# Vision transformer tower: multi-level patch embedding, attention, routed and shared experts

A Trainium2 kernel in raw Bass, and a series of changes to it. Each change is traced through the code, then its result is given.

Each engine runs its own queue inside one `nc.Block()`, and named semaphores order the queues. The tensor engine builds patch tokens at three levels, and `fuse` projects them into regions of the PSUM tensor `bank`; the scalar engine's `copy_h` moves these into `h` and counts `h_in`. The vector engine then takes row moments and normalizes, and attention runs image by image: `project_q`, `project_k` and `project_v` feed `scores`, `turn_probs`, `values` and `project_out`, reusing the eight banks. Many products are formed from a high part and a remainder (`xt_hi`, `xt_lo`) to keep precision. A shared expert and eight routed experts follow; their weights are loaded from the sync queue, and `add_rows` on the gpsimd queue adds the routed results into `out`.

## The inputs

The reference program's inputs, by name, type and shape:

~~~text
x: float32 [4, 3, 64, 64]
L0_tok_W0: float32 [64, 48]
L0_tok_b0: float32 [64]
L0_tok_W1: float32 [64, 192]
L0_tok_b1: float32 [64]
L0_tok_W2: float32 [64, 768]
L0_tok_b2: float32 [64]
L0_tok_Wf: float32 [192, 192]
L0_tok_bf: float32 [192]
L0_tok_idx0: int32 [4096]
L0_tok_idx1: int32 [1024]
L0_tok_idx2: int32 [256]
L0_attn_W_qkv: float32 [2304, 192]
L0_attn_W_out: float32 [192, 768]
L0_ffn_Wr: float32 [192, 8]
L0_ffn_w1: float32 [8, 192, 768]
L0_ffn_w3: float32 [8, 192, 768]
L0_ffn_w2: float32 [8, 768, 192]
L0_ffn_s1: float32 [192, 768]
L0_ffn_s3: float32 [192, 768]
L0_ffn_s2: float32 [768, 192]
~~~

## The kernel

This version passes the check below. Parts that the changes do not touch are left out, as marked.

~~~python
from contextlib import ExitStack
import numpy as np
import concourse.bass as bass
from concourse import mybir
ALU = mybir.AluOpType
ACT = mybir.ActivationFunctionType
AX = mybir.AxisListType
F32 = mybir.dt.float32
F32R = mybir.dt.float32r
I32 = mybir.dt.int32
P = 128
B = 4
CH = 3
GP = 16
EMB = 64
N1, C1 = 1024, 12
N2, C2 = 256, 48
X12 = 8 * B * C1 + 2 * B * C2
TOK = 256
N = B * TOK
NT = N // P
D = 192
KC = 2
TAIL = D - P
DW = P + 2 * TAIL
PLANES = 3
HEADS = 12
DH = 64
INNER = HEADS * DH
PAIRS = HEADS // 2
LOGIT_GAIN = 8.0
EXPERTS = 8
FF = 768
FM = FF // P
CAP = 320
CT = (P, P, CAP - 2 * P)
SLOTS = EXPERTS * CAP
DROPPED = 8192.0
SHARED_CHUNK = 512
RSQRT_START = float(0x5F3759DF)
RW = DW + 2
INIT_ROWS = 5
TRASH = N
LN_EPS = 1e-5
W13 = 2 * FF
def vit_tower(nc, ins, out):
    with ExitStack() as ctx:
        def sem(name):
            return ctx.enter_context(nc.semaphore(name))
        def sb(name, shape, dt=F32, where=ctx):
            return where.enter_context(nc.sbuf_tensor(name, shape, dt))
        slots_in = nc.dram_tensor("slots_in", [SLOTS, RW], F32, kind="Internal").ap()
        bank = ctx.enter_context(nc.psum_tensor("bank", [P, 8, 512], F32))
# ... lines 54 to 168 left out
        tok_copied = sem("tok_copied")
        fused = sem("fused")
        h_in = sem("h_in")
        wq_split = sem("wq_split")
        early_zeroed = sem("early_zeroed")
# ... lines 174 to 208 left out
        sct_copied = sem("sct_copied")
        sc_lo_ready = sem("sc_lo_ready")
        rank_rows = sem("rank_rows")
        rank_read = sem("rank_read")
        slot_ready = sem("slot_ready")
        gu_done = sem("gu_done")
        gate_ready = sem("gate_ready")
        hid_ready = sem("hid_ready")
        xdt_done = sem("xdt_done")
        xd_hi_ready = sem("xd_hi_ready")
        xd_lo_ready = sem("xd_lo_ready")
        ye_done = sem("ye_done")
        ye_copied = sem("ye_copied")
        ys_done = sem("ys_done")
        ys_read = sem("ys_read")
        onehot = we[:].rearrange("p a c n -> p (a c n)")
        STEPS = ["t2", "o2", "i2_0", "i2_1", "t1", "o1", "t0_0", "a_0", "t0_1", "a_1"]
        STEP = {s: i + 1 for i, s in enumerate(STEPS)}
        FUSED_AT = (((2, 0), (2, 1), (3, 0), (3, 1)), ((0, 0), (1, 0), (7, 0), (7, 1)))
        NPRE = 6
        X2_BANK = (6, 7, 6, 1)
        MSTEPS = [(c, m) for c in range(N // SHARED_CHUNK) for m in range(FM)]
        GROUPS = [(k, g) for k in range(2) for g in range(NT // 4)]
        block = ctx.enter_context(nc.Block())
        @block.sync
        def _(sp):
            sp.dma_start(idx0[:], ins["idx0"]).then_inc(idx_in, 16)
            sp.dma_start(idx12[:], ins["idx12"].broadcast_to((P, N1 + N2))).then_inc(idx12_in, 16)
            sp.dma_start(patch_no[:], ins["patch_no"]).then_inc(idx12_in, 16)
            sp.dma_start(x12[:], ins["x12"]).then_inc(x12_in, 16)
            raw_qkv = raw[:].rearrange("p a c -> p (a c)")[:, 0:KC * 3 * INNER]
            for dst, src in ((ident, "ident"), (w2t, "w2t"), (w1t, "w1t"), (w0t, "w0t"), (i1m, "i1m"), (i2m, "i2m"),
                             (bcat, "bcat"), (wft, "wft"), (tri, "tri"), (iota8, "iota8"), (token_no, "token_no"),
                             (trash_no, "trash_no")):
                sp.dma_start(dst[:], ins[src]).then_inc(consts_in, 16)
            sp.dma_start(wr_raw[:], ins["wr"]).then_inc(wr_in, 16)
            sp.dma_start(raw_qkv, ins["wqkv"]).then_inc(wqkv_in, 16)
            sp.dma_start(wo[:], ins["wo"]).then_inc(wo_in, 16)
            sp.wait_ge(g0_in[1], 16 * GP)
            sp.dma_start(w2s[:], ins["w2"][EXPERTS]).then_inc(w2s_in, 16)
            for e in range(2):
                sp.dma_start(w2e[:, e], ins["w2"][e]).then_inc(w2e_in[e], 16)
            sp.wait_ge(empty_ready, 2)
            rows = slots_in.rearrange("(q p r) d -> q p (r d)", p=P, r=INIT_ROWS)
            for q in range(SLOTS // (P * INIT_ROWS)):
                sp.dma_start(rows[q], empty[:].rearrange("p r d -> p (r d)")).then_inc(slots_empty, 16)
            sp.dma_start(out[TRASH:TRASH + CAP].rearrange("(p r) d -> p r d", r=INIT_ROWS),
                         empty[0:CAP // INIT_ROWS, :, 0:D]).then_inc(out_base, 16)
            sp.wait_ge(wq_split, 2)
            sp.dma_start(raw[:, 0], ins["w13"][EXPERTS]).then_inc(raw_in[0], 16)
            sp.dma_start(raw[:, 1], ins["w13"][0]).then_inc(raw_in[1], 16)
            sp.wait_ge(raw_split, 1)
            sp.dma_start(raw[:, 0], ins["w13"][1]).then_inc(raw_in[0], 16)
            sp.wait_ge(scattered, 16 * 2 * NT)
            def load_slots(e, par):
                full = slots_in[bass.ds(e * CAP, 2 * P), :].rearrange("(t p) d -> p t d", p=P)
                sp.dma_start(xd[:, par, 0:2, :], full).then_inc(xd_in[par], 16)
                sp.dma_start(xd[0:CT[2], par, 2, :], slots_in[bass.ds(e * CAP + 2 * P, CT[2]), :]).then_inc(xd_in[par], 16)
            def load_up(e, par):
                sp.wait_ge(raw_split, e + 2)
                sp.dma_start(raw[:, 1 - par], ins["w13"][bass.ds(e + 2, 1)].rearrange("o p c -> (o p) c")).then_inc(raw_in[1 - par], 16)
            def load_down(e, par):
                sp.wait_ge(ye_done, 3 * e + 3)
                sp.dma_start(w2e[:, par], ins["w2"][bass.ds(e + 2, 1)].rearrange("o p m d -> (o p) m d")).then_inc(w2e_in[par], 16)
# ... lines 273 to 293 left out
        def _(pool):
            nc.gpsimd.memset(empty[:], 0.0).then_inc(empty_ready, 1)
            pool.wait_ge(idx_in, 16)
            for half in range(2):
                for g in range(GP):
                    c = half * GP + g
                    nc.gpsimd.indirect_dma_start(out=g0[:, half, g, :], out_offset=None, in_=ins["x0"],
                                                 in_offset=bass.IndirectOffsetOnAxis(ap=idx0[:, c:c + 1], axis=0)).then_inc(g0_in[half], 16)
            def split(n, dst):
                src = raw[:, n % 2]
                pool.wait_ge(raw_in[n % 2], 16 * (n // 2 + 1))
                nc.gpsimd.tensor_scalar(dst[:, 0:2].rearrange("p c n -> p (c n)"), src, 1.0, 0.0, ALU.mult, ALU.add).then_inc(pool_hi, 1)
                pool.wait_ge(pool_hi, n + 1)
                nc.gpsimd.tensor_tensor(dst[:, 2], src[:, 0:W13], dst[:, 0].bitcast(F32), ALU.subtract).then_inc(pool_lo, 1)
                pool.wait_ge(pool_lo, n + 1)
                nc.gpsimd.tensor_tensor(dst[TAIL:P, 1], src[TAIL:P, W13:2 * W13], dst[TAIL:P, 1].bitcast(F32), ALU.subtract).then_inc(raw_split, 1)
                pool.wait_ge(raw_split, n + 1)
            pool.wait_ge(g0_in[0], 16 * GP)
            pool.wait_ge(g0_in[1], 16 * GP)
            split(0, ws[:])
            pool.wait_ge(picked, 3)
# ... lines 315 to 329 left out
            def add_rows(e, par, before=None):
                if before is not None:
                    pool.wait_ge(added[1 - par], before)
                for s, rows in enumerate(CT):
                    pool.wait_ge(ye_copied, 3 * e + s + 1)
                    pool.sem_inc(reg_waited, 1)
                    nc.gpsimd.indirect_dma_start(out=out, out_offset=bass.IndirectOffsetOnAxis(ap=wn[0:rows, par, s, 1:2].bitcast(I32), axis=0),
                                                 in_=ye[0:rows, par, s, :], in_offset=None,
                                                 compute_op=ALU.add).then_inc(added[par], 16)
            def next_hi(e, par, landed):
                pool.wait_ge(raw_in[1 - par], 16 * landed)
                pool.wait_ge(gu_done, len(MSTEPS) + FM * e + FM)
                pool.sem_inc(reg_waited, 1)
                nc.gpsimd.tensor_scalar(we[:, par, 0:2].rearrange("p c n -> p (c n)"), raw[:, 1 - par], 1.0, 0.0, ALU.mult, ALU.add).then_inc(pool_hi, 1)
# ... lines 344 to 357 left out
        def _(pe):
            mm = nc.tensor.matmul
            def product(dst, w, x_hi, x_lo):
                mm(dst, w[:, 2], x_hi[:, 0], start=True, stop=False)
                mm(dst, w[:, 0], x_lo[:, 0], start=False, stop=False)
                mm(dst, w[:, 1], x_lo[:, 1], start=False, stop=False)
                mm(dst, w[:, 1], x_hi[:, 1], start=False, stop=False)
                return mm(dst, w[:, 0], x_hi[:, 0], start=False, stop=True)
            def product_by_token(dst, x_hi, x_lo, w):
                mm(dst, x_hi[:, 0], w[:, 2], start=True, stop=False)
                mm(dst, x_lo[:, 0], w[:, 0], start=False, stop=False)
                mm(dst, x_lo[:, 1], w[:, 1], start=False, stop=False)
                mm(dst, x_hi[:, 1], w[:, 1], start=False, stop=False)
                return mm(dst, x_hi[:, 0], w[:, 0], start=False, stop=True)
            pe.wait_ge(x12_split, 2)
            pe.wait_ge(picks, 1)
            for q in range(2):
                for i, part in enumerate((x12_lo, x12_hi)):
                    for k in range(2):
                        at = 8 * B * C1 + (k * B + 2 * q) * C2
                        t = mm(bank[0:2 * C2, 6, q * N2:(q + 1) * N2], part[:, at:at + 2 * C2], onehot[:, 8 * N1 + k * N2:8 * N1 + (k + 1) * N2],
                               start=(i == 0 and k == 0), stop=(i == 1 and k == 1))
            t.then_inc(picked, 1)
# ... lines 381 to 392 left out
            for g in range(8):
                t = mm(bank[0:EMB, 2, 0:EMB], x2t[:, g].rearrange("p b t -> p (b t)"), w2t[:, g], start=(g == 0), stop=(g == 7))
            t.then_inc(pe_tok, 1)
            pe.wait_ge(tok_copied, STEP["o2"])
            for half in range(2):
                mm(bank[0:EMB, 6 + half, :], o2s[:], i2m[:, half], start=True, stop=True).then_inc(pe_tok, 1)
            pe.wait_ge(picks, 2)
            for half in range(2):
                for i, part in enumerate((x12_lo, x12_hi)):
                    for k in range(8):
                        t = mm(bank[0:B * C1, 4 + half, :], part[:, k * B * C1:(k + 1) * B * C1],
                               onehot[:, k * N1 + half * 512:k * N1 + (half + 1) * 512], start=(i == 0 and k == 0), stop=(i == 1 and k == 7))
                t.then_inc(picked, 1)
# ... lines 406 to 415 left out
            for q in range(2):
                for c in range(2):
                    t = mm(bank[:, 3, q * EMB:(q + 1) * EMB], x1t[:, c, 2 * q:2 * q + 2].rearrange("p b t -> p (b t)"), w1t[:, c],
                           start=(c == 0), stop=(c == 1))
            t.then_inc(pe_tok, 1)
            pe.wait_ge(tok_copied, STEP["o1"])
            for half in range(2):
                for q in range(2):
                    mm(bank[EMB:P, 4 + half, q * TOK:(q + 1) * TOK], o1s[:, q], i1m[:, half], start=True, stop=True)
            def turn_half(half):
                pe.wait_ge(grouped_0, half + 1)
                for b in range(B):
                    t = nc.tensor.transpose(bank[0:GP * CH, half, b * P:(b + 1) * P], s0[:, half, b], ident[:])
                t.then_inc(pe_tok, 1)
            def level_0(half):
                pe.wait_ge(tok_copied, STEP[f"t0_{half}"])
                mm(bank[0:EMB, 4 + half, :], w0t[:], x0t[:, half].rearrange("p b t -> p (b t)"),
                   start=True, stop=True).then_inc(pe_tok, 1)
            def fuse(half, b, done):
                at = FUSED_AT[half][b]
                dst = bank[:, at[0], at[1] * D:(at[1] + 1) * D]
                mm(dst, cat_a[:, half, b], wft[:, 0], start=True, stop=False)
                t = mm(dst, cat_b[:, half, b], wft[0:EMB + 1, 1], start=False, stop=True)
                if done:
                    t.then_inc(fused, 1)
            turn_half(0)
            level_0(0)
            pe.wait_ge(tok_copied, STEP["a_0"])
            fuse(0, 0, False)
            fuse(0, 1, True)
            turn_half(1)
            fuse(0, 2, False)
            fuse(0, 3, True)
            level_0(1)
            pe.wait_ge(tok_copied, STEP["a_1"])
            fuse(1, 0, True)
            fuse(1, 1, True)
            fuse(1, 2, False)
            fuse(1, 3, True)
            def turn_x(b):
                pe.wait_ge(xn_ready, b + 1)
                for c in range(KC):
                    for half in range(2):
                        t = nc.tensor.transpose(bank[:, 6, c * TOK + half * P:c * TOK + (half + 1) * P],
                                                xn[:, half, c * P:(c + 1) * P], ident[:])
                t.then_inc(xt_done, 1)
            def project(col):
                product(bank[:, 4, 0:TOK], wq[:, :, col:col + P], xt_hi, xt_lo).then_inc(proj_done, 1)
            def project_q(b, p, first=False):
                if not first:
                    pe.wait_ge(k_ready, PAIRS * b + p)
                if p == 0:
                    pe.wait_ge(xt_lo_ready, b + 1)
                project(p * P)
            def project_k(b, p):
                pe.wait_ge(q_ready, PAIRS * b + p + 1)
                project(INNER + p * P)
            def project_v(side, sh, bk):
                cols = slice(2 * INNER + side * (INNER // 2), 2 * INNER + (side + 1) * (INNER // 2))
                rows = slice(sh * P, (sh + 1) * P)
                product_by_token(bank[:, bk, 0:INNER // 2], xt_hi[:, :, rows], xt_lo[:, :, rows], wq[:, :, cols]).then_inc(vproj_done, 1)
            def scores(b, hd):
                u = HEADS * b + hd
                if hd % 2 == 0:
                    pe.wait_ge(q_ready, PAIRS * b + hd // 2 + 1)
                    pe.wait_ge(k_ready, PAIRS * b + hd // 2 + 1)
                if hd >= 2:
                    pe.wait_ge(exp_done, u - 1)
                for half in range(2):
                    t = mm(bank[:, hd % 2, half * TOK:(half + 1) * TOK], qt[:, hd // 2 % 2, half * P:(half + 1) * P],
                           kz[:, hd // 2 % 2, hd % 2], start=True, stop=True)
                t.then_inc(scores_done, 1)
            def turn_probs(b, hd):
                u = HEADS * b + hd
                pe.wait_ge(norm_done, u + 1)
                if hd >= 2:
                    pe.wait_ge(pt_ready, u - 1)
                for sh in range(2):
                    for half in range(2):
                        t = nc.tensor.transpose(bank[:, 2 + hd % 2, sh * TOK + half * P:sh * TOK + (half + 1) * P],
                                                prob[:, hd % 2, half, sh * P:(sh + 1) * P], ident[:])
                t.then_inc(pt_done, 1)
            def values(b, hd):
                u = HEADS * b + hd
                pe.wait_ge(pt_ready, u + 1)
                if hd == 0:
                    pe.wait_ge(v_ready, 4 * b + 2)
                if hd == HEADS // 2:
                    pe.wait_ge(v_ready, 4 * b + 4)
                if hd % 2 == 0 and hd:
                    pe.wait_ge(o_ready, PAIRS * b + hd // 2)
                rows = slice(hd % 2 * DH, (hd % 2 + 1) * DH)
                for sh in range(2):
                    t = mm(bank[rows, 5, 0:TOK], v[:, sh, hd * DH:(hd + 1) * DH], prob_t[:, hd % 2, sh],
                           start=(sh == 0), stop=(sh == 1))
                t.then_inc(pv_done, 1)
            def project_out(b, half, bk):
                pe.wait_ge(o_ready, PAIRS * b + PAIRS)
                for p in range(PAIRS):
                    t = mm(bank[:, bk, 0:D], ot[:, p, half * P:(half + 1) * P], wo[:, p], start=(p == 0), stop=(p == PAIRS - 1))
                t.then_inc(oproj_done, 1)
            turn_x(0)
            pe.wait_ge(wq_split, 2)
            pe.wait_ge(early_zeroed, 1)
            project_q(0, 0, first=True)
            pe.wait_ge(h_in, 5)
            project_v(0, 0, 7)
            project_k(0, 0)
            pe.wait_ge(xt_lo_ready, 1)
            project_v(0, 1, 6)
            project_q(0, 1)
            pe.wait_ge(wo_in, 16)
            project_k(0, 1)
            scores(0, 0)
            def image(b, last):
                for hd in range(HEADS):
                    if hd < HEADS - 1:
                        scores(b, hd + 1)
                    elif not last:
                        scores(b + 1, 0)
                    if hd < HEADS - 4:
                        (project_k if hd % 2 else project_q)(b, hd // 2 + 2)
                    elif not last:
                        (project_k if hd % 2 else project_q)(b + 1, hd // 2 - 4)
# ... lines 540 to 563 left out
            def turn_x2(q):
                pe.wait_ge(xn2_ready, 2 * q + 2)
                if q == 0:
                    pe.wait_ge(v_ready, 4 * B)
                if q == 2:
                    pe.wait_ge(x2_lo_ready, 1)
                for c in range(KC):
                    for i in range(2):
                        t = nc.tensor.transpose(bank[:, X2_BANK[q], c * TOK + i * P:c * TOK + (i + 1) * P],
                                                xs[:, 0, 2 * q + i, c * P:(c + 1) * P], ident[:])
                t.then_inc(x2t_done, 1)
            with pe.Fori(0, B - 1) as b:
                image(b, False)
            image(B - 1, True)
            def logits(tiles):
                for t in tiles:
                    rows = slice(t * P, (t + 1) * P)
                    x = product_by_token(bank[:, 0, t * EXPERTS:(t + 1) * EXPERTS], x2_hi[:, :, rows], x2_lo[:, :, rows], wr)
                return x
            def hidden(n, weights, m, x_hi, x_lo, cols, w):
                pair = 4 + 2 * (m % 2)
                if not (isinstance(n, int) and n < 2):
                    pe.wait_ge(hid_ready, n - 1)
                for half in range(2):
                    at = half * FF + m * P
                    t = product(bank[:, pair + half, 0:w], weights[:, :, at:at + P], x_hi[:, :, cols], x_lo[:, :, cols])
                t.then_inc(gu_done, 1)
            def shared_hidden(n):
                c, m = MSTEPS[n]
                hidden(n, ws, m, x2_hi, x2_lo, slice(c * SHARED_CHUNK, (c + 1) * SHARED_CHUNK), SHARED_CHUNK)
# ... lines 594 to 645 left out
            def turn_slots(e, par, first=False):
                if first:
                    pe.wait_ge(ys_read, NT)
                else:
                    pe.wait_ge(xd_lo_ready, e)
                pe.wait_ge(xd_in[par], 32 * (e // 2 + 1) if isinstance(e, int) else 32 * (e_pair[0] + 1))
                for c in range(KC):
                    for s, rows in enumerate(CT):
                        t = nc.tensor.transpose(bank[:, c, s * P:s * P + rows], xd[0:rows, par, s, c * P:(c + 1) * P],
                                                ident[0:rows, 0:rows])
                t.then_inc(xdt_done, 1)
            e_pair = [0]
            def expert(e, par, last):
                pe.wait_ge(xd_lo_ready, e + 1)
                pe.wait_ge(raw_split, e + 2)
                for m in range(FM):
                    hidden(len(MSTEPS) + FM * e + m, we[:, par], m, xd_hi, xd_lo, slice(0, CAP), CAP)
                if not last:
                    if par == 1:
# ... lines 665 to 667 left out
                pe.wait_ge(hid_ready, len(MSTEPS) + FM * e + FM)
                for s, rows in enumerate(CT):
                    if not (isinstance(e, int) and 3 * e + s < 2):
                        pe.wait_ge(ye_copied, 3 * e + s - 1)
                    for m in range(FM):
                        t = mm(bank[0:rows, 2 + (3 * par + s) % 2, 0:D], he[:, m, s * P:s * P + rows], w2e[:, par, m],
                               start=(m == 0), stop=(m == FM - 1))
                    t.then_inc(ye_done, 1)
            turn_slots(0, 0, first=True)
            e_pair_now = [0]
            expert(0, 0, False)
# ... lines 679 to 685 left out
            expert(EXPERTS - 2, 0, False)
            expert(EXPERTS - 1, 1, True)
        @block.scalar
        def _(sc):
            fn = nc.scalar.activation
            def copied(step, *ops):
                sc.wait_ge(pe_tok, STEP[step])
                for x in ops:
                    last = x()
                last.then_inc(tok_copied, 1)
            def grouped_rows(dst, src, g):
                return fn(dst.rearrange("p b (g c) -> p g b c", g=g), src.rearrange("p (g b c) -> p g b c", g=g, b=dst.shape[1]), ACT.Copy)
            sc.wait_ge(picked, 1)
            fn(x2p[:].rearrange("p q n -> p (q n)"), bank[0:2 * C2, 6, :], ACT.Copy).then_inc(picked_copied, 1)
            sc.wait_ge(turned, 1)
            for q in range(2):
                x = grouped_rows(s2g[:, 2 * q:2 * q + 2], bank[:, 7, q * 4 * C2:(q + 1) * 4 * C2], 2)
            x.then_inc(grouped, 1)
            copied("t2", lambda: fn(x2t[:].rearrange("p g b t -> p b g t"), bank[0:96, 0, :].rearrange("p (b g t) -> p b g t", b=B, g=8), ACT.Copy))
            copied("o2", lambda: fn(o2s[:], bank[0:EMB, 2, 0:EMB], ACT.Copy))
            sc.wait_ge(consts_in, 16 * 12)
            for half in range(2):
                copied(f"i2_{half}", lambda: fn(cat_b[0:EMB, half].rearrange("p b t -> p (b t)"), bank[0:EMB, 6 + half, :],
                                                ACT.Identity, bias=bcat[0:EMB, 1:2]))
            for half in range(2):
                sc.wait_ge(picked, 2 + half)
                fn(x1p[:, half * 512:(half + 1) * 512], bank[0:B * C1, 4 + half, :], ACT.Copy).then_inc(picked_copied, 1)
            sc.wait_ge(turned, 2)
            grouped_rows(s1g[:], bank[:, 0, 0:8 * B * C1], 8).then_inc(grouped, 1)
            copied("t1", lambda: fn(x1t[:].rearrange("p c b t -> p b c t"), bank[0:96, 1, :].rearrange("p (b c t) -> p b c t", b=B, c=2), ACT.Copy))
            copied("o1", lambda: fn(o1s[:].rearrange("p q e -> p (q e)"), bank[:, 3, 0:2 * EMB], ACT.Copy))
            def copy_half(half):
                copied(f"t0_{half}", lambda: fn(x0t[:, half].rearrange("p b t -> p (b t)"), bank[0:GP * CH, half, :], ACT.Copy))
            def copy_level_0(half):
                copied(f"a_{half}", lambda: fn(cat_a[:, half].rearrange("p b t -> p (b t)"), bank[:, 4 + half, :],
                                               ACT.Identity, bias=bcat[:, 0:1]))
            def copy_h(n, half, b, images):
                bk, place = FUSED_AT[half][b]
                sc.wait_ge(fused, n)
                fn(h[:].rearrange("p (b i) d -> p i b d", i=2)[:, half, b:b + images],
                   bank[:, bk, place * D:(place + images) * D].rearrange("p (b d) -> p b d", b=images), ACT.Copy).then_inc(h_in, 1)
            copy_half(0)
            copy_level_0(0)
            copy_h(1, 0, 0, 2)
            copy_half(1)
            copy_h(2, 0, 2, 2)
            copy_level_0(1)
            copy_h(3, 1, 0, 1)
            copy_h(4, 1, 1, 1)
            copy_h(5, 1, 2, 2)
            def copy_x(b):
                sc.wait_ge(xt_done, b + 1)
                fn(xt_hi[:].rearrange("p c t -> p (c t)"), bank[:, 6, :], ACT.Copy).then_inc(xt_hi_ready, 1)
            def copy_q(b, p):
                sc.wait_ge(proj_done, HEADS * b + 2 * p + 1)
                fn(qt[:, p % 2], bank[:, 4, 0:TOK], ACT.Copy, scale=LOGIT_GAIN).then_inc(q_ready, 1)
            def copy_v(n, side, sh, bk):
                sc.wait_ge(vproj_done, n)
                fn(v[:, sh, side * (INNER // 2):(side + 1) * (INNER // 2)], bank[:, bk, 0:INNER // 2], ACT.Copy).then_inc(v_ready, 1)
            def exps(b, hd):
                sc.wait_ge(max_ready, HEADS * b + hd + 1)
                for half in range(2):
                    last = fn(prob[:, hd % 2, half], bank[:, hd % 2, half * TOK:(half + 1) * TOK], ACT.Exp,
                              bias=negmax[:, hd % 2, half:half + 1], accum_out=rowsum[:, hd % 2, half:half + 1])
                last.then_inc(exp_done, 1)
            def copy_probs(b, hd):
                u = HEADS * b + hd
                sc.wait_ge(pt_done, u + 1)
                if hd >= 2:
                    sc.wait_ge(pv_done, u - 1)
                fn(prob_t[:, hd % 2].rearrange("p s t -> p (s t)"), bank[:, 2 + hd % 2, :], ACT.Copy).then_inc(pt_ready, 1)
            def copy_o(b, p):
                sc.wait_ge(pv_done, HEADS * b + 2 * p + 2)
                fn(ot[:, p], bank[:, 5, 0:TOK], ACT.Copy).then_inc(o_ready, 1)
            copy_x(0)
            copy_q(0, 0)
# ... lines 762 to 793 left out
            def copy_x2(q):
                sc.wait_ge(x2t_done, q + 1)
                fn(x2_hi[:, :, q * TOK:(q + 1) * TOK], bank[:, X2_BANK[q], :].rearrange("p (c t) -> p c t", c=KC), ACT.Copy).then_inc(x2_hi_ready, 1)
            with sc.Fori(0, B - 1) as b:
                image(b, False)
            image(B - 1, True)
            def silu(n, m, w):
                sc.wait_ge(gu_done, n + 1)
                if not (isinstance(n, int) and n < 2):
                    sc.wait_ge(hid_ready, n - 1)
                fn(gate[:, m % 2, 0:w], bank[:, 4 + 2 * (m % 2), 0:w], ACT.Silu).then_inc(gate_ready, 1)
            for n in range(NPRE):
                silu(n, MSTEPS[n][1], SHARED_CHUNK)
                if n == 1:
                    copy_x2(3)
                    sc.wait_ge(xn2_ready, NT)
                    fn(xs[:, 1, :, 0:DW], xs[:, 0, :, 0:DW], ACT.Copy).then_inc(xs1_ready, 1)
                if n == 2:
                    sc.wait_ge(lsh_ready, 1)
                    fn(big[1][:], big[0][:], ACT.Exp).then_inc(ex_ready, 1)
            sc.wait_ge(late_zeroed, 3)
            sc.wait_ge(sct_done, 1)
            fn(sc_hi[0:EXPERTS], bank[0:EXPERTS, 0:2, :].rearrange("p a c -> p (a c)"), ACT.Copy).then_inc(sct_copied, 1)
            sc.wait_ge(sct_done, 2)
            fn(oh_t[0:EXPERTS, 0], bank[0:EXPERTS, 2:4, :].rearrange("p a c -> p (a c)"), ACT.Copy).then_inc(sct_copied, 1)
            sc.wait_ge(sct_done, 3)
            fn(oh_t[0:EXPERTS, 1], bank[0:EXPERTS, 0:2, :].rearrange("p a c -> p (a c)"), ACT.Copy).then_inc(sct_copied, 1)
            for n in range(NPRE, len(MSTEPS)):
                silu(n, MSTEPS[n][1], SHARED_CHUNK)
            def split_slots(e):
                sc.wait_ge(xdt_done, e + 1)
                fn(xd_hi[:], bank[:, 0:KC, 0:CAP], ACT.Copy).then_inc(xd_hi_ready, 1)
            def copy_out(e, par, stored=None):
                if stored is not None:
                    sc.wait_ge(added[par], stored)
                for s, rows in enumerate(CT):
                    sc.wait_ge(ye_done, 3 * e + s + 1)
                    fn(ye[0:rows, par, s], bank[0:rows, 2 + (3 * par + s) % 2, 0:D], ACT.Copy,
                       scale=wn[0:rows, par, s, 0:1]).then_inc(ye_copied, 1)
            def expert(e, par, last, stored=None):
                for m in range(FM):
                    silu(len(MSTEPS) + FM * e + m, m, CAP)
                if not last:
                    split_slots(e + 1)
                copy_out(e, par, stored)
# ... lines 839 to 847 left out
        def _(vec):
# ... lines 849 to 851 left out
            def step(x):
                x.then_inc(dve, 1)
                steps[0] += 1
                vec.wait_ge(dve, offset[0] + steps[0])
# ... lines 856 to 866 left out
            nc.vector.memset(cat_b[EMB:EMB + 1].rearrange("p h b t -> p (h b t)"), 1.0)
            nc.vector.memset(kz[:].rearrange("p a b t -> p (a b t)"), 0.0).then_inc(early_zeroed, 1)
            def split_lo(src, dst, cols, signal):
                tt(dst[:, 2, cols], src[:, 0, cols], dst[:, 0, cols].bitcast(F32), ALU.subtract)
                tt(dst[TAIL:P, 1, cols], src[TAIL:P, 1, cols], dst[TAIL:P, 1, cols].bitcast(F32), ALU.subtract).then_inc(signal, 1)
# ... lines 872 to 881 left out
            vec.wait_ge(wq_split, 1)
            split_lo(raw_qkv, wq, slice(0, 3 * INNER), wq_split)
            def regroup(half):
                vec.wait_ge(g0_in[half], 16 * GP)
                nc.vector.tensor_copy(s0[:, half].rearrange("p b (g c) -> p b g c", g=GP),
                                      g0[:, half].rearrange("p g (b c) -> p b g c", b=B)).then_inc(grouped_0, 1)
            def inv_std_steps(m, a, n):
                cols = slice(a, a + n)
                var, y, t, half_v = ve[:, cols], rstd[:, cols], nt1[:, cols], hv[:, cols]
                yield ts(var, m[:, cols, 1], LN_EPS, None, ALU.add)
                yield ts(y.bitcast(I32), var.bitcast(I32), 1, None, ALU.arith_shift_right)
                yield ts(y.bitcast(I32), y.bitcast(I32), -1.0, RSQRT_START, ALU.mult, ALU.add)
                yield ts(half_v, var, -0.5, None, ALU.mult)
                for _ in range(3):
                    yield tt(t, y, y, ALU.mult)
                    yield tt(t, t, half_v, ALU.mult)
                    yield stt(y, t, 1.5, y, ALU.add, ALU.mult)
            def inv_std(m, a, n):
                for x in inv_std_steps(m, a, n):
                    step(x)
            def half_moments(half, images):
                for b in images:
                    c = half * B + b
                    step(nc.vector.bn_stats(stats[:, c], h[:, 2 * b + half]))
                    step(nc.vector.bn_aggr(mv[:, c], stats[:, c]))
            regroup(0)
            regroup(1)
            for q in range(2):
                vec.wait_ge(h_in, q + 1)
                half_moments(0, (2 * q, 2 * q + 1))
            inv_std(mv, 0, B)
            vec.wait_ge(h_in, 3)
            half_moments(1, (0,))
            inv_std(mv, B, 1)
            def normalize(b):
                for half in range(2):
                    t = 2 * b + half
                    m = mv[:, bass.ds(half * B + b, 1), 0]
                    r = rstd[:, bass.ds(half * B + b, 1)]
                    for to, cols in ((slice(0, D), slice(0, D)), (slice(D, DW), slice(P, D))):
                        x = ts(xn[:, half, to], h[:, bass.ds(t, 1), cols].rearrange("p o d -> p (o d)"), m, r, ALU.subtract, ALU.mult)
                x.then_inc(xn_ready, 1)
            def rest_x(b):
                vec.wait_ge(xt_hi_ready, b + 1)
                tt(xt_lo[:].rearrange("p c t -> p (c t)"), bank[:, 6, :], xt_hi[:].rearrange("p c t -> p (c t)").bitcast(F32),
                   ALU.subtract).then_inc(xt_lo_ready, 1)
            def copy_k(b, p):
                vec.wait_ge(proj_done, HEADS * b + 2 * p + 2)
                nc.vector.tensor_copy(kz[0:DH, p % 2, 0], bank[0:DH, 4, 0:TOK])
                nc.vector.tensor_copy(kz[DH:P, p % 2, 1], bank[DH:P, 4, 0:TOK]).then_inc(k_ready, 1)
            def head_max(b, hd):
                vec.wait_ge(scores_done, HEADS * b + hd + 1)
                nc.vector.tensor_reduce(negmax[:, hd % 2], bank[:, hd % 2, :].rearrange("p (h s) -> p h s", h=2), AX.X, ALU.max,
                                        negate=True).then_inc(max_ready, 1)
            def head_norm(b, hd):
                vec.wait_ge(exp_done, HEADS * b + hd + 1)
                step(nc.vector.reciprocal(rinv[:, hd % 2], rowsum[:, hd % 2]))
                for half in range(2):
                    x = ts(prob[:, hd % 2, half], prob[:, hd % 2, half], rinv[:, hd % 2, half:half + 1], None, ALU.mult)
                x.then_inc(norm_done, 1)
            normalize(0)
            rest_x(0)
            vec.wait_ge(h_in, 4)
            half_moments(1, (1,))
            copy_k(0, 0)
            vec.wait_ge(h_in, 5)
            half_moments(1, (2, 3))
            inv_std(mv, B + 1, B - 1)
            copy_k(0, 1)
            head_max(0, 0)
            head_norm(0, 0)
            def earlier_moments():
                for t in range(NT - 2):
                    yield nc.vector.bn_aggr(mv2[:, t], stats2[:, t])
                yield from inv_std_steps(mv2, 0, NT - 2)
            def image(b, last):
                moments = earlier_moments()
                for hd in range(HEADS):
                    if hd < HEADS - 1:
                        head_max(b, hd + 1)
                    elif not last:
                        head_max(b + 1, 0)
                    if hd in (1, 3, 5, 7):
                        copy_k(b, hd // 2 + 2)
# ... lines 966 to 994 left out
            def normalize_2(t):
                ts(xs[:, 0, t, 0:D], h[:, t], mv2[:, t, 0:1], rstd[:, t:t + 1], ALU.subtract, ALU.mult)
                ts(xs[:, 0, t, D:DW], h[:, t, P:D], mv2[:, t, 0:1], rstd[:, t:t + 1], ALU.subtract, ALU.mult).then_inc(xn2_ready, 1)
            def rest_x2(q):
                vec.wait_ge(x2_hi_ready, q + 1)
                cols = slice(q * TOK, (q + 1) * TOK)
                tt(x2_lo[:, :, cols], bank[:, X2_BANK[q], :].rearrange("p (c t) -> p c t", c=KC), x2_hi[:, :, cols].bitcast(F32),
                   ALU.subtract).then_inc(x2_lo_ready, 1)
# ... lines 1003 to 1008 left out
            offset[0] = per_image * (B - 2)
            image(B - 1, True)
            for t in (NT - 2, NT - 1):
                step(nc.vector.bn_aggr(mv2[:, t], stats2[:, t]))
# ... lines 1013 to 1015 left out
            def wide(x):
                return x.unsqueeze(2).to_broadcast([P, NT, EXPERTS])
            def mul_hidden(n, m, dst, w):
                vec.wait_ge(gate_ready, n + 1)
                tt(dst, gate[:, m % 2, 0:w], bank[:, 5 + 2 * (m % 2), 0:w], ALU.mult).then_inc(hid_ready, 1)
            done = [0]
            def shared_mul():
                n = done[0]
                if n < len(MSTEPS):
                    c, m = MSTEPS[n]
                    mul_hidden(n, m, hs[:, m, c * SHARED_CHUNK:(c + 1) * SHARED_CHUNK], SHARED_CHUNK)
                    done[0] += 1
# ... lines 1028 to 1045 left out
            def choose(k, vals, top, idx):
                step(nc.vector.tensor_reduce(top, vals, AX.X, ALU.max))
                step(tt(key, vals, wide(top), ALU.is_lt))
                step(stt(key, key, float(EXPERTS), iota8[:], ALU.mult, ALU.add))
                step(nc.vector.tensor_reduce(idx, key, AX.X, ALU.min))
                step(tt(oh[:, k], iota8[:], wide(idx), ALU.is_equal))
# ... lines 1052 to 1106 left out
            def rest_slots(e, par, added_before=None):
                vec.wait_ge(xd_hi_ready, e + 1)
                if added_before is not None:
                    vec.wait_ge(added[par], added_before)
                nc.vector.tensor_copy(wn[:, par, 0:2], xd[:, par, 0:2, DW:RW])
                nc.vector.tensor_copy(wn[0:CT[2], par, 2], xd[0:CT[2], par, 2, DW:RW])
                tt(xd_lo[:], bank[:, 0:KC, 0:CAP], xd_hi[:].bitcast(F32), ALU.subtract).then_inc(xd_lo_ready, 1)
            def next_lo(e, par, m):
                w = W13 // (FM // 2)
                cols = slice(m // 2 * w, (m // 2 + 1) * w)
                src, dst = raw[:, par].rearrange("p (c n) -> p c n", c=KC), we[:, 1 - par]
                if m == 0:
                    vec.wait_ge(pool_hi, e + 3)
                if m % 2 == 0:
                    tt(dst[:, 2, cols], src[:, 0, cols], dst[:, 0, cols].bitcast(F32), ALU.subtract)
                else:
                    x = tt(dst[TAIL:P, 1, cols], src[TAIL:P, 1, cols], dst[TAIL:P, 1, cols].bitcast(F32), ALU.subtract)
                    if m == FM - 1:
                        x.then_inc(raw_split, 1)
            def expert(e, par, added_before=None, splits=True):
                if not (isinstance(e, int) and e == 0):
                    vec.wait_ge(ye_done, 3 * e)
                for m in range(FM):
                    mul_hidden(len(MSTEPS) + FM * e + m, m, he[:, m], CAP)
                    if splits:
                        next_lo(e, par, m)
                if not (isinstance(e, int) and e == EXPERTS - 1):
                    rest_slots(e + 1, 1 - par, added_before)
# ... lines 1135 to 1142 left out
def _interp(n_in, n_out):
    pos = (np.arange(n_out, dtype=np.float32) + np.float32(0.5)) * np.float32(n_in / n_out) - np.float32(0.5)
    pos = np.clip(pos, 0.0, n_in - 1).astype(np.float32)
    i0 = np.floor(pos).astype(np.int64)
    i1 = np.minimum(i0 + 1, n_in - 1)
    w = (pos - i0).astype(np.float32)
    m = np.zeros((n_in, n_out), np.float32)
    m[i0, np.arange(n_out)] += np.float32(1.0) - w
    m[i1, np.arange(n_out)] += w
    return m
def _layout(x, W0, b0, W1, b1, W2, b2, Wf, bf, idx0, idx1, idx2, Wqkv, Wout, Wr, w1, w3, w2, s1, s3, s2):
    def patches(p):
        n = 64 // p
        return x.reshape(B, CH, n, p, n, p).transpose(2, 4, 0, 3, 5, 1).reshape(n * n, B * p * p * CH)
# ... lines 1157 to 1189 left out
    def chunks(w):
        tail = np.concatenate([w[..., P:, :], w[..., P:, :]], -2)
        return np.stack([w[..., 0:P, :], tail], -2)
# ... lines 1193 to 1200 left out
def kernel(x, L0_tok_W0, L0_tok_b0, L0_tok_W1, L0_tok_b1, L0_tok_W2, L0_tok_b2, L0_tok_Wf, L0_tok_bf,
# ... lines 1202 to 1210 left out
    ins = {k: nc.dram_tensor(f"in_{k}", a.shape, mybir.dt.from_np(a.dtype), kind="ExternalInput").ap() for k, a in arrays.items()}
    out = nc.dram_tensor("out_tokens", (N + CAP, D), F32, kind="ExternalOutput").ap()
# ... lines 1213 to 1216 left out
~~~

## The check

Each version is built for the chip and then run in the instruction-level simulator with its race detector on. The run must end, and the outputs must be finite and agree with the reference within bounds. A version can fail by a data race (a PSUM bank conflict among them), a semaphore race, a deadlock, NaN or inf, wrong values, a read of memory that it has not written, or a refusal by the build. The simulator fills memory that was never written with NaN and refuses most reads of bytes that still belong to an earlier tile.

## Change 1, to the kernel above

This one passes the check and is taken as given; a later change starts from it.

~~~diff
--- before.py
+++ after.py
@@ -244,7 +244,6 @@
             sp.dma_start(wr_raw[:], ins["wr"]).then_inc(wr_in, 16)
             sp.dma_start(raw_qkv, ins["wqkv"]).then_inc(wqkv_in, 16)
             sp.dma_start(wo[:], ins["wo"]).then_inc(wo_in, 16)
-            sp.wait_ge(g0_in[1], 16 * GP)
             sp.dma_start(w2s[:], ins["w2"][EXPERTS]).then_inc(w2s_in, 16)
             for e in range(2):
                 sp.dma_start(w2e[:, e], ins["w2"][e]).then_inc(w2e_in[e], 16)
@@ -432,8 +431,7 @@
                 mm(bank[0:EMB, 4 + half, :], w0t[:], x0t[:, half].rearrange("p b t -> p (b t)"),
                    start=True, stop=True).then_inc(pe_tok, 1)
             def fuse(half, b, done):
-                at = FUSED_AT[half][b]
-                dst = bank[:, at[0], at[1] * D:(at[1] + 1) * D]
+                dst = bank[:, (2, 6)[half] + b // 2, b % 2 * D:(b % 2 + 1) * D]
                 mm(dst, cat_a[:, half, b], wft[:, 0], start=True, stop=False)
                 t = mm(dst, cat_b[:, half, b], wft[0:EMB + 1, 1], start=False, stop=True)
                 if done:
@@ -448,7 +446,7 @@
             fuse(0, 3, True)
             level_0(1)
             pe.wait_ge(tok_copied, STEP["a_1"])
-            fuse(1, 0, True)
+            fuse(1, 0, False)
             fuse(1, 1, True)
             fuse(1, 2, False)
             fuse(1, 3, True)
@@ -518,7 +516,6 @@
             pe.wait_ge(wq_split, 2)
             pe.wait_ge(early_zeroed, 1)
             project_q(0, 0, first=True)
-            pe.wait_ge(h_in, 5)
             project_v(0, 0, 7)
             project_k(0, 0)
             pe.wait_ge(xt_lo_ready, 1)
@@ -719,20 +716,18 @@
             def copy_level_0(half):
                 copied(f"a_{half}", lambda: fn(cat_a[:, half].rearrange("p b t -> p (b t)"), bank[:, 4 + half, :],
                                                ACT.Identity, bias=bcat[:, 0:1]))
-            def copy_h(n, half, b, images):
-                bk, place = FUSED_AT[half][b]
-                sc.wait_ge(fused, n)
-                fn(h[:].rearrange("p (b i) d -> p i b d", i=2)[:, half, b:b + images],
-                   bank[:, bk, place * D:(place + images) * D].rearrange("p (b d) -> p b d", b=images), ACT.Copy).then_inc(h_in, 1)
+            def copy_h(half, q):
+                sc.wait_ge(fused, 2 * half + q + 1)
+                fn(h[:].rearrange("p (b i) d -> p i b d", i=2)[:, half, 2 * q:2 * q + 2],
+                   bank[:, (2, 6)[half] + q, 0:2 * D].rearrange("p (b d) -> p b d", b=2), ACT.Copy).then_inc(h_in, 1)
             copy_half(0)
             copy_level_0(0)
-            copy_h(1, 0, 0, 2)
+            copy_h(0, 0)
             copy_half(1)
-            copy_h(2, 0, 2, 2)
+            copy_h(0, 1)
             copy_level_0(1)
-            copy_h(3, 1, 0, 1)
-            copy_h(4, 1, 1, 1)
-            copy_h(5, 1, 2, 2)
+            copy_h(1, 0)
+            copy_h(1, 1)
             def copy_x(b):
                 sc.wait_ge(xt_done, b + 1)
                 fn(xt_hi[:].rearrange("p c t -> p (c t)"), bank[:, 6, :], ACT.Copy).then_inc(xt_hi_ready, 1)
@@ -941,10 +936,9 @@
                 x.then_inc(norm_done, 1)
             normalize(0)
             rest_x(0)
-            vec.wait_ge(h_in, 4)
             half_moments(1, (1,))
             copy_k(0, 0)
-            vec.wait_ge(h_in, 5)
+            vec.wait_ge(h_in, 4)
             half_moments(1, (2, 3))
             inv_std(mv, B + 1, B - 1)
             copy_k(0, 1)
~~~

## Change 2, to the kernel above

~~~diff
--- before.py
+++ after.py
@@ -481,9 +481,10 @@
                     pe.wait_ge(k_ready, PAIRS * b + hd // 2 + 1)
                 if hd >= 2:
                     pe.wait_ge(exp_done, u - 1)
+                rows = slice(hd % 2 * DH, (hd % 2 + 1) * DH)
                 for half in range(2):
-                    t = mm(bank[:, hd % 2, half * TOK:(half + 1) * TOK], qt[:, hd // 2 % 2, half * P:(half + 1) * P],
-                           kz[:, hd // 2 % 2, hd % 2], start=True, stop=True)
+                    t = mm(bank[:, hd % 2, half * TOK:(half + 1) * TOK], qt[rows, hd // 2 % 2, half * P:(half + 1) * P],
+                           kz[rows, hd // 2 % 2, hd % 2], start=True, stop=True)
                 t.then_inc(scores_done, 1)
             def turn_probs(b, hd):
                 u = HEADS * b + hd
@@ -518,7 +519,6 @@
             pe.wait_ge(wq_split, 2)
             pe.wait_ge(early_zeroed, 1)
             project_q(0, 0, first=True)
-            pe.wait_ge(h_in, 5)
             project_v(0, 0, 7)
             project_k(0, 0)
             pe.wait_ge(xt_lo_ready, 1)
~~~

The change restricts the operands of each matmul in `scores` to the head's 64 partitions of `qt` and `kz`, and removes the `h_in` wait before `project_v(0, 0, 7)`. Two things are to be checked: whether the rows left out contribute only zeros to each head's logits, and whether `copy_h(5, 1, 2, 2)` has read bank 7 before `project_v(0, 0, 7)` writes it.

`nc.vector.memset(kz[:]...)` zeroes all of `kz`, and `copy_k` fills only `kz[0:DH, p % 2, 0]` and `kz[DH:P, p % 2, 1]`. An even head contracts over `kz[:, ..., 0]`, whose partitions 64 to 127 stay zero; an odd head over `kz[:, ..., 1]`, whose partitions 0 to 63 stay zero. The new `rows` is 0 to 63 for even heads and 64 to 127 for odd ones, so the 64 products left out are all zero and the logits keep their value. Both operands start at the same partition, 0 or 64, which the TensorE page of the Trainium skill allows as a row position. Even and odd heads write different banks, `hd % 2`.

`copy_h(5, 1, 2, 2)` reads bank 7, and `copy_x(0)` follows it on ScalarE's strict FIFO queue. `copy_x(0)` raises `xt_hi_ready` to 1, which releases `rest_x(0)`, which raises `xt_lo_ready` to 1. `project_q(0, 0, first=True)` has p = 0 and waits for that count, and `project_v(0, 0, 7)` is queued after it. The removed wait asked for something this chain already delivers.

Verdict: it passes the check.

Result: the version passed the check.

## Change 3, on top of change 1

This one passes the check and is taken as given; some later changes start from it.

~~~diff
--- before.py
+++ after.py
@@ -224,7 +224,6 @@
         onehot = we[:].rearrange("p a c n -> p (a c n)")
         STEPS = ["t2", "o2", "i2_0", "i2_1", "t1", "o1", "t0_0", "a_0", "t0_1", "a_1"]
         STEP = {s: i + 1 for i, s in enumerate(STEPS)}
-        FUSED_AT = (((2, 0), (2, 1), (3, 0), (3, 1)), ((0, 0), (1, 0), (7, 0), (7, 1)))
         NPRE = 6
         X2_BANK = (6, 7, 6, 1)
         MSTEPS = [(c, m) for c in range(N // SHARED_CHUNK) for m in range(FM)]
~~~

## Change 4, on top of change 3

~~~diff
--- before.py
+++ after.py
@@ -935,9 +935,10 @@
                 x.then_inc(norm_done, 1)
             normalize(0)
             rest_x(0)
+            vec.wait_ge(h_in, 4)
             half_moments(1, (1,))
             copy_k(0, 0)
-            vec.wait_ge(h_in, 4)
+            vec.wait_ge(h_in, 5)
             half_moments(1, (2, 3))
             inv_std(mv, B + 1, B - 1)
             copy_k(0, 1)
~~~

The change makes the vector engine wait for `h_in` at 4 before `half_moments(1, (1,))` and at 5 before `half_moments(1, (2, 3))`. Two things are to be checked: whether `copy_h(1, 1)` can raise `h_in` to 4 without needing vector work queued behind that wait, and whether the `copy_h` calls raise `h_in` to 5.

`copy_h(1, 1)` waits for `fused` at 4, which `fuse(1, 3, True)` supplies on the tensor engine after `tok_copied` reaches `STEP["a_1"]`, 10. Vector work beneath that, such as `regroup(0)` and `regroup(1)`, is queued far ahead of the new wait. Moreover `rest_x(0)`, the line just before it, needs `xt_hi_ready` from `copy_x(0)`, and `copy_x(0)` stands behind `copy_h(1, 1)` on the scalar queue. `h_in` is thus already 4 when `vec.wait_ge(h_in, 4)` is reached, and that wait passes.

In the version it starts from, the scalar engine makes four calls: `copy_h(0, 0)`, `copy_h(0, 1)`, `copy_h(1, 0)` and `copy_h(1, 1)`. Each runs once and ends in `.then_inc(h_in, 1)`, so `h_in` ends at 4.

`vec.wait_ge(h_in, 5)` therefore holds the vector queue. Behind it stand `copy_k(0, 1)` and `head_max(0, 0)`. `max_ready` stays 0, so `exps(0, 0)` waits for 1 on the scalar engine; `k_ready` stays 1, so `project_q(0, 2)` waits for 2 on the tensor engine. All three queues stand still with `h_in` at 4, a deadlock.

Verdict: it deadlocks.

Result: the version deadlocked.

~~~text
DeadlockException: Deadlock detected!
simulate(): machine quiescent with 34 timeline(s) still parked — deadlock:
  core 0 I-2356: parked on DeviceAcquire { device: Engine { engine: Activation, component: WAIT_STAGE }, role: OTHER, parts: DeviceParts { mask: 65535, mode: 0 } }
  core 0 I-2356: parked on SemWait { wait: SyncWait { sync_type: semaphore, id: 146, ant_name: Some("max_ready"), wait_mode: sem_ge_imm, wait_value: Some(1), wait_reg: None }, receive_overhead_ns: 8 }
  core 0 I-2357: parked on DeviceAcquire { device: Engine { engine: Activation, component: WAIT_STAGE }, role: OTHER, parts: DeviceParts { mask: 65535, mode: 0 } }
  core 0 I-2359: parked on DeviceAcquire { device: Engine { engine: Activation, component: WAIT_STAGE }, role: OTHER, parts: DeviceParts { mask: 65535, mode: 0 } }
[cut]
~~~

## Change 5, on top of change 3

~~~diff
--- before.py
+++ after.py
@@ -515,6 +515,7 @@
             pe.wait_ge(wq_split, 2)
             pe.wait_ge(early_zeroed, 1)
             project_q(0, 0, first=True)
+            pe.wait_ge(h_in, 5)
             project_v(0, 0, 7)
             project_k(0, 0)
             pe.wait_ge(xt_lo_ready, 1)
~~~

The change adds a tensor-engine wait for `h_in` at 5 between `project_q(0, 0, first=True)` and `project_v(0, 0, 7)`. Two things are to be checked: whether the read of bank 7 by `copy_h(1, 1)` is complete before `project_v(0, 0, 7)` writes that bank, and whether the `copy_h` calls raise `h_in` to the count awaited.

`project_q(0, 0, first=True)` has p = 0 and waits for `xt_lo_ready` at 1. That comes from `rest_x(0)`, which waits for `xt_hi_ready` from `copy_x(0)`, and `copy_x(0)` follows `copy_h(1, 1)` on ScalarE's strict FIFO queue. `project_v(0, 0, 7)` is queued after `project_q`, so the read of bank 7 precedes the write without the new line.

In the version it starts from, `h_in` is raised by `copy_h(0, 0)`, `copy_h(0, 1)`, `copy_h(1, 0)` and `copy_h(1, 1)`, once each. The count ends at 4, and the new line is `pe.wait_ge(h_in, 5)`.

The tensor engine stops there with one projection done. `project_v(0, 0, 7)` never issues, so `vproj_done` stays 0 and `copy_v` cannot pass its wait on the scalar engine. `project_k(0, 0)` never issues either, so `proj_done` stays 1 and `copy_k(0, 0)` holds the vector engine at a wait for 2. The four `copy_h` calls are spent, and the queues that stand still leave `h_in` at 4: the kernel deadlocks.

Verdict: it deadlocks.

Result: the version deadlocked.

~~~text
DeadlockException: Deadlock detected!
simulate(): machine quiescent with 62 timeline(s) still parked — deadlock:
  core 0 I-2351: parked on SemWait { wait: SyncWait { sync_type: semaphore, id: 143, ant_name: Some("vproj_done"), wait_mode: sem_ge_imm, wait_value: Some(1), wait_reg: None }, receive_overhead_ns: 8 }
  core 0 I-2353: parked on DeviceAcquire { device: Engine { engine: Activation, component: WAIT_STAGE }, role: OTHER, parts: DeviceParts { mask: 65535, mode: 0 } }
  core 0 I-2355: parked on DeviceAcquire { device: Engine { engine: Activation, component: WAIT_STAGE }, role: OTHER, parts: DeviceParts { mask: 65535, mode: 0 } }
  core 0 I-2357: parked on DeviceAcquire { device: Engine { engine: Activation, component: WAIT_STAGE }, role: OTHER, parts: DeviceParts { mask: 65535, mode: 0 } }
[cut]
~~~

## Change 6, on top of change 2

~~~diff
--- before.py
+++ after.py
@@ -432,8 +432,7 @@
                 mm(bank[0:EMB, 4 + half, :], w0t[:], x0t[:, half].rearrange("p b t -> p (b t)"),
                    start=True, stop=True).then_inc(pe_tok, 1)
             def fuse(half, b, done):
-                at = FUSED_AT[half][b]
-                dst = bank[:, at[0], at[1] * D:(at[1] + 1) * D]
+                dst = bank[:, (2, 6)[half] + b // 2, b % 2 * D:(b % 2 + 1) * D]
                 mm(dst, cat_a[:, half, b], wft[:, 0], start=True, stop=False)
                 t = mm(dst, cat_b[:, half, b], wft[0:EMB + 1, 1], start=False, stop=True)
                 if done:
@@ -519,6 +518,7 @@
             pe.wait_ge(wq_split, 2)
             pe.wait_ge(early_zeroed, 1)
             project_q(0, 0, first=True)
+            pe.wait_ge(h_in, 5)
             project_v(0, 0, 7)
             project_k(0, 0)
             pe.wait_ge(xt_lo_ready, 1)
~~~

The change computes the destination in `fuse` from `half` and `b` instead of `FUSED_AT`, and puts back the `h_in` wait before `project_v(0, 0, 7)`. Two things are to be checked: whether `h_in` reaches 5 without work queued behind that wait, and whether every region that `copy_h` reads through `FUSED_AT` is the one `fuse` wrote for that half and image.

Five calls of `fuse` pass `True`: (0, 1), (0, 3), (1, 0), (1, 1) and (1, 3). They match the five `copy_h` waits, each of which adds one to `h_in`. All five `copy_h` calls precede `copy_x(0)` on the scalar queue, and `project_q(0, 0, first=True)` already depends on `copy_x(0)` through `xt_lo_ready`. The count of 5 needs nothing queued behind the wait.

For the first half, the formula and `FUSED_AT` both give banks 2 and 3. For the second half `fuse` writes images 0 and 1 to bank 6 and images 2 and 3 to bank 7, while `copy_h` reads image 0 at (0, 0), image 1 at (1, 0) and images 2 and 3 in bank 7.

The bank 0 read meets stale bytes: the rows that `grouped_rows` copied into `s1g`, `bank[:, 0, 0:8 * B * C1]`, had filled columns 0 to 383 on every partition. That is a wrong value, visible only in the outputs. `copy_h(4, 1, 1, 1)` next reads `bank[:, 1, 0:192]` on 128 partitions. Bank 1 has held `t1` rows, taken as `bank[0:96, 1, :]`, and `turn_half(1)` rows on partitions 0 to 47. No line shown writes or reads its partitions 96 to 127 before this, so they are unwritten and the read is refused.

Verdict: it reads memory that it has not written, or goes out of bounds.

Result: the version read memory that it had not written, or went out of bounds.

~~~text
RuntimeError: Attempt to read data for psum tensor bank (id: 1) accessed memory that's partially uninitialized
~~~
